# A change to a kernel

A Trainium2 kernel in raw Bass. Each change is traced through the code before it is run; then its result is given, and at the end why.

## The inputs

From the reference program:

~~~python
kernel_name = 'mk_recurrent_d1_jaxref_r2_4894c2'
_drawn_inputs = setup_inputs
def setup_inputs(seed: int=0):
    np.random.seed(seed)
    _w = jnp.asarray
    def _L0_attn_setup():
        import jax, jax.numpy as jnp
        import numpy as np
        LN_EPS = 1e-05
        key = jax.random.key(seed)
        ks = jax.random.split(key, 5)
        B, S, E, H = (4, 512, 512, 16)
        sd = E ** (-0.5)
        return {'x': jax.random.normal(ks[0], (B, S, E), jnp.float32), 'Wq': jax.random.normal(ks[1], (E, E), jnp.float32) * sd, 'Wk': jax.random.normal(ks[2], (E, E), jnp.float32) * sd, 'Wv': jax.random.normal(ks[3], (E, E), jnp.float32) * sd, 'bias_table': jax.random.normal(ks[4], (2 * S - 1, H), jnp.float32) * 0.02, 'ln_gamma': jnp.ones((E,), jnp.float32), 'ln_beta': jnp.zeros((E,), jnp.float32)}
    _L0_attn_in = _L0_attn_setup()
    def _L0_ffn_setup():
        import jax, jax.numpy as jnp
        import numpy as np
        import math
        BETA = 0.9
        THRESHOLD = 1.0
        NUM_STEPS = 5
        ALPHA = 2.0
        @jax.custom_vjp
        def spike_fn(u):
            return (u > 0).astype(u.dtype)
        def _spike_fwd(u):
            return (spike_fn(u), u)
        def _spike_bwd(u, g):
            s = jnp.pi / 2.0 * ALPHA * u
            return (g * (ALPHA / 2.0) / (1.0 + s * s),)
        spike_fn.defvjp(_spike_fwd, _spike_bwd)
        key = jax.random.key(seed)
        k1, k2, k3 = jax.random.split(key, 3)
        n_embd = 512
        x = jax.random.normal(k1, (4, 1024, n_embd), dtype=jnp.float32)
        W_fc = jax.random.normal(k2, (4 * n_embd, n_embd), dtype=jnp.float32) / math.sqrt(n_embd)
        W_proj = jax.random.normal(k3, (n_embd, 4 * n_embd), dtype=jnp.float32) / math.sqrt(4 * n_embd)
        return {'x': x, 'W_fc': W_fc, 'W_proj': W_proj}
    _L0_ffn_in = _L0_ffn_setup()
    _d = {'L0_attn_x': _L0_attn_in['x'], 'L0_attn_Wq': _L0_attn_in['Wq'], 'L0_attn_Wk': _L0_attn_in['Wk'], 'L0_attn_Wv': _L0_attn_in['Wv'], 'L0_attn_bias_table': _L0_attn_in['bias_table'], 'L0_attn_ln_gamma': _L0_attn_in['ln_gamma'], 'L0_attn_ln_beta': _L0_attn_in['ln_beta'], 'L0_ffn_W_fc': _L0_ffn_in['W_fc'], 'L0_ffn_W_proj': _L0_ffn_in['W_proj']}
    _x0 = _d['L0_attn_x']
    _d['L0_attn_x'] = jax.random.normal(jax.random.fold_in(jax.random.key(seed), 1), (8, 1024, 512), dtype=_x0.dtype)
    del _x0
    return _d
def setup_inputs(seed=0):
    import zlib
    import numpy as np
    out = dict(_drawn_inputs(seed))
    spreads = {'L0_attn_ln_gamma': (1.0, 0.2), 'L0_attn_ln_beta': (0.0, 0.1)}
    factors = {'L0_attn_Wq': 6.036, 'L0_attn_Wk': 5.863}
    for name, (base, spread) in spreads.items():
        noise = np.random.default_rng([zlib.crc32(name.encode()), seed]).standard_normal(out[name].shape)
        drawn = base * np.exp(spread * noise) if base else spread * noise
        out[name] = jnp.asarray(drawn.astype(out[name].dtype))
    for name, factor in factors.items():
        out[name] = (out[name] * factor).astype(out[name].dtype)
    return out
~~~

## The kernel

This version passes the check below. Parts that the changes do not touch are left out, as marked.

~~~python
import math
from contextlib import ExitStack
import numpy as np
import concourse.bass as bass
from concourse import mybir
ALU = mybir.AluOpType
ACT = mybir.ActivationFunctionType
F32 = mybir.dt.float32
F16 = mybir.dt.float16
BF16 = mybir.dt.bfloat16
I32 = mybir.dt.int32
AX = mybir.AxisListType.X
P = 128
BANK = 512
LN_EPS = 1e-5
STEPS = 5
BETA = 0.9
EXPONENT = 0x7F800000
EXP_LN_SET = 6
EB = 4
FB = 16
TERMS = ((0, 0), (0, 1), (1, 0))
def spike_thresholds():
    f = np.float32
    def spikes(y):
        mem, count = f(0.0), 0
        for _ in range(STEPS):
            mem = f(f(f(f(BETA) * mem) + y) - f(1.0 if mem > f(1.0) else 0.0))
            count += int(mem > f(1.0))
        return count
    found = []
    for n in range(1, STEPS + 1):
        low, high = f(0.0), f(2.0)
        while np.nextafter(low, high) < high:
            middle = f((low + high) / f(2.0))
            low, high = (low, middle) if spikes(middle) >= n else (middle, high)
        found.append(float(high))
    return found
def gate_steps():
    gates = [n / STEPS / (1.0 + math.exp(-n / STEPS)) for n in range(STEPS + 1)]
    return [b - a for a, b in zip(gates, gates[1:])]
def load_exp_ln_tables(nc, act):
    act.add_instruction(mybir.InstLoadActFuncSet(
        name=nc.get_next_instruction_name(), engine=mybir.EngineType.Activation,
        ins=[], outs=[], act_func_set_id=EXP_LN_SET))
def wait(eng, s, value):
    if not (isinstance(value, int) and value <= 0):
        eng.wait_ge(s, value)
class SpikingGate:
    def __init__(self, nc, ctx, d):
        self.nc, self.d = nc, d
        sem = lambda name: ctx.enter_context(nc.semaphore(name))
        sb = lambda name, shape: ctx.enter_context(nc.sbuf_tensor(name, shape, F32))
        self.recurrence_or_probs = sb("recurrence_or_probs", [P, 4, 4, 512])
        self.gate_or_tokens = sb("gate_or_tokens", [P, 12, 512])
        self.x_or_gate = sb("x_or_gate", [P, 4, 512])
        self.gamma_beta = sb("gamma_beta", [P, 2, 512])
        self.gamma, self.beta = self.gamma_beta[:, 0, :], self.gamma_beta[:, 1, :]
        self.y, self.spikes = self.recurrence_or_probs[:, 1], self.recurrence_or_probs[:, 2]
        self.product = self.spikes
        self.thresholds = spike_thresholds()
        self.further = gate_steps()
        self.gate = self.gate_or_tokens[:, 0:4]
        self.last_y = self.gate
        self.base = self.x_or_gate
        self.xT_first = self.gate_or_tokens[:, 4:12].rearrange("p a n -> p (a n)").bitcast(F16).rearrange(
            "p (a k s) -> p a k s", a=2, k=EB)
        self.y_ready = sem("y_ready")
        self.counted = sem("counted")
        self.gated = sem("gated")
        self.sig_done = sem("sig_done")
        self.norm_loaded = sem("norm_loaded")
        self.base_loaded = sem("base_loaded")
        self.multiplied = sem("multiplied")
        self.last_counted = sem("last_counted")
        self.gate_stored = sem("gate_stored")
    def load_base(self, eng, c):
        wait(eng, self.gate_stored, c * 32)
        eng.dma_start(self.base[:], self.d["x"].rearrange("(c t p) e -> c p t e", p=P, t=4)[c]).then_inc(self.base_loaded, 16)
    def multiply(self, c, t):
        pool, gate, product, done = self.nc.gpsimd, self.gate[:, t, :], self.product[:, t, :], (c * 4 + t) * 3
        if t == 0:
            pool.wait_ge(self.norm_loaded, 32)
            pool.wait_ge(self.base_loaded, c * 16 + 16)
        pool.wait_ge(self.gated, c * 4 + t + 1)
        self.nc.gpsimd.tensor_tensor(product, gate, self.beta, ALU.mult).then_inc(self.multiplied, 1)
        pool.wait_ge(self.multiplied, done + 1)
        self.nc.gpsimd.tensor_tensor(self.base[:, t, :], self.base[:, t, :], product, ALU.add).then_inc(self.multiplied, 1)
        pool.wait_ge(self.multiplied, done + 2)
        self.nc.gpsimd.tensor_tensor(gate, gate, self.gamma, ALU.mult).then_inc(self.multiplied, 1)
        pool.wait_ge(self.multiplied, done + 3)
    def last_step(self, n, gate):
        pool, NC = self.nc.gpsimd, self.d["x"].shape[0] // 512
        if n < 36:
            t, i, adds = n // 9, (n % 9 + 1) // 2, n % 9 and n % 9 % 2 == 0
            spare = self.last_y[:, 0, :] if t == 3 else gate[:, t + 1, :]
            if n == 0:
                pool.wait_ge(self.y_ready, NC * 4)
            if adds:
                self.nc.gpsimd.tensor_tensor(gate[:, t, :], gate[:, t, :], spare, ALU.add).then_inc(self.last_counted, 1)
            else:
                self.nc.gpsimd.tensor_scalar(spare if i else gate[:, t, :], self.last_y[:, t, :], self.thresholds[i],
                                             self.further[i], ALU.is_ge, ALU.mult).then_inc(self.last_counted, 1)
            pool.wait_ge(self.last_counted, n + 1)
        else:
            t, m = (n - 36) // 3, (n - 36) % 3
            if n == 36:
                pool.wait_ge(self.base_loaded, NC * 16)
            if m == 0:
                op = self.nc.gpsimd.tensor_tensor(self.last_y[:, t, :], gate[:, t, :], self.beta, ALU.mult)
            elif m == 1:
                op = self.nc.gpsimd.tensor_tensor(self.base[:, t, :], self.base[:, t, :], self.last_y[:, t, :], ALU.add)
            else:
                op = self.nc.gpsimd.tensor_tensor(gate[:, t, :], gate[:, t, :], self.gamma, ALU.mult)
            op.then_inc(self.multiplied, 1)
            pool.wait_ge(self.multiplied, (NC - 1) * 12 + n - 35)
    def store(self, eng, c, gate=None):
        eng.wait_ge(self.multiplied, c * 12 + 12)
        for name, tiles in (("gate", self.gate if gate is None else gate), ("base", self.base[:])):
            eng.dma_start(self.d[name].rearrange("(c t p) e -> c p t e", p=P, t=4)[c], tiles).then_inc(self.gate_stored, 16)
    def count_spikes(self, c, t, i):
        dve, y, spikes = self.nc.vector, self.y[:, t, :], self.spikes[:, t, :]
        if i == 0:
            dve.wait_ge(self.y_ready, c * 4 + t + 1)
            wait(dve, self.multiplied, c * 12)
            op = self.nc.vector.tensor_scalar(spikes, y, self.thresholds[0], None, ALU.is_ge)
        else:
            dve.wait_ge(self.counted, c * 20 + t * STEPS + i)
            op = self.nc.vector.scalar_tensor_tensor(spikes, y, self.thresholds[i], spikes, ALU.is_ge, ALU.add)
        op.then_inc(self.counted, 1)
    def gate_tile(self, c, t):
        dve, gate = self.nc.vector, self.gate[:, t, :]
        dve.wait_ge(self.sig_done, c * 12 + t * 3 + 3)
        self.nc.vector.scalar_tensor_tensor(gate, self.spikes[:, t, :], 1.0 / STEPS, gate,
                                            ALU.mult, ALU.mult).then_inc(self.gated, 1)
    def sigmoid(self, c, t, i):
        act, gate = self.nc.scalar, self.gate[:, t, :]
        if i == 0:
            act.wait_ge(self.counted, c * 20 + t * STEPS + STEPS)
            if t == 0:
                wait(act, self.gate_stored, c * 32)
            op = self.nc.scalar.activation(gate, self.spikes[:, t, :], ACT.Exp, scale=-1.0 / STEPS)
        else:
            act.wait_ge(self.sig_done, c * 12 + t * 3 + i)
            if i == 1:
                op = self.nc.scalar.activation(gate, gate, ACT.Ln, bias=1.0)
            else:
                op = self.nc.scalar.activation(gate, gate, ACT.Exp, scale=-1.0)
        op.then_inc(self.sig_done, 1)
HEADS = 16
HD = 32
HG = 4
S = 1024
TB = S // P
SLOT_STEPS = 16
SCALE = 512.0 ** -0.5
TW = S
TABLE_COLS = S - 1 + P
ROWS = 3 * HD
TILE_LAG = 3
WEIGH_LAG = 3
TURN_AT = {c * 8 + 5 + (c == 0) + h: (c + 1, 2 * h) for c in range(15) for h in range(2)}
FIRST_TILES = 2 * (SLOT_STEPS - TILE_LAG)
FIRST_QK_MID = {14 * 8 + 6: 1}
FIRST_QK_END = {14 * 8 + 5: 0, 14 * 8 + 6: 2, 14 * 8 + 7: 3}
SQUARE_AT = {14: (0, 0), 15: (1, 0), 16: (2, 0)}
QKV_AT = {22: 0, 23: 1, 30: 2}
QKV_LO_AT = {23: 0, 30: 1, 31: 2}
TURNS_AT = ({4: (0, 1), 5: (2, 3)}, {3: (0, 1), 4: (2, 3)})
TURNS_LO_AT = ({5: (0, 1), 6: (2, 3)}, {4: (0, 1), 5: (2, 3)})
GATES_AT = ({4: (0,), 5: (1,), 6: (2,)}, {4: (0,), 6: (1, 2)})
class FirstGroup:
    def __init__(self, nc, ctx):
        self.nc = nc
        sem = lambda name: ctx.enter_context(nc.semaphore(name))
        shared = ctx.enter_context(nc.sbuf_tensor("x_or_queries", [P, 3, 4, 512], F32))
        half = lambda i: shared[:, i].rearrange("p a n -> p (a n)").bitcast(F16)
        self.x_in, self.xn = shared[:, 0], shared[:, 1]
        self.xn_part = half(2).rearrange("p (a t n) -> p a t n", a=2, t=4)
        self.turns = shared[:, 0].rearrange("p a n -> p (a n)").rearrange("p (j t n) -> p j t n", j=4, t=2)
        self.turn_part = half(1).rearrange("p (a j t n) -> p a j t n", a=2, j=4, t=2)
        self.nat = half(0).rearrange("p (w a s) -> p w a s", w=2, a=2)
        self.qst = half(1).rearrange("p (j s) -> p j s", j=HG)
        self.kst = half(2).rearrange("p (j s) -> p j s", j=HG)
        self.ones_set = sem("first_ones_set")
        self.qk_ps = sem("qk_ps")
        self.qk_hi = sem("qk_hi")
        self.qk_read = sem("qk_read")
        self.stacked = [sem(f"stacked{j}") for j in range(HG)]
        self.nmax = ctx.enter_context(nc.sbuf_tensor("nmax", [P, 2, HG, TB], F32))
        self.den = ctx.enter_context(nc.sbuf_tensor("den", [P, 2, HG, TB], F32))
        self.lnd = ctx.enter_context(nc.sbuf_tensor("lnd", [P, 2, HG, 4], F32))
        self.sub = ctx.enter_context(nc.sbuf_tensor("sub", [P, 3, HG, 4], F32))
        self.unit = ctx.enter_context(nc.sbuf_tensor("unit", [P, HG, 4], F32))
        self.subT = ctx.enter_context(nc.sbuf_tensor("subT", [P, 2, 4, HG, HD], F16))
        self.sub_rows = ctx.enter_context(nc.sbuf_tensor("sub_rows", [P, 2, 512], F16))
        self.sub_set = sem("sub_set")
        self.ln_done = sem("ln_done")
        self.sub_step = sem("sub_step")
        self.rows_ps = sem("rows_ps")
        self.rows_read = sem("rows_read")
        self.rows_loaded = [sem(f"rows_loaded{i}") for i in range(2)]
        self.s_done = sem("s_done")
        self.max_done = sem("max_done")
        self.sum_done = sem("sum_done")
    def of_tile(self, i):
        return i % 16 // 4, i // 16 * 4 + i % 4
    def set_constants(self, pool):
        self.nc.gpsimd.memset(self.unit[:], 1.0).then_inc(self.sub_set, 1)
        self.nc.gpsimd.memset(self.subT[:], 0.0).then_inc(self.sub_set, 1)
        pool.wait_ge(self.sub_set, 2)
    def subtracted(self, pool, G, par, half):
        n, sub, step = G * 2 + half, self.sub, self.sub_step
        base = n * 6
        pool.wait_ge(self.ln_done, n + 1)
        wait(pool, self.rows_ps, n - 1)
        wait(pool, step, base)
        columns = lambda r: self.subT[:, half, :, :, r].rearrange("p q j -> p j q")
        self.nc.gpsimd.tensor_tensor(sub[:, 0], self.nmax[:, par, :, half * 4:half * 4 + 4], self.lnd[:, half],
                                     ALU.subtract).then_inc(step, 1)
        for r in range(2):
            pool.wait_ge(step, base + 2 * r + 1)
            self.nc.gpsimd.tensor_tensor(columns(r), sub[:, r], self.unit[:], ALU.mult).then_inc(step, 1)
            pool.wait_ge(step, base + 2 * r + 2)
            self.nc.gpsimd.tensor_tensor(sub[:, r + 1], sub[:, r], columns(r), ALU.subtract).then_inc(step, 1)
        pool.wait_ge(step, base + 5)
        self.nc.gpsimd.tensor_tensor(columns(2), sub[:, 2], self.unit[:], ALU.mult).then_inc(step, 1)
    def ln_sums(self, act, G, par, half):
        act.wait_ge(self.sum_done, G * 32 + half * 16 + 16)
        self.nc.scalar.activation(self.lnd[:, half], self.den[:, par, :, half * 4:half * 4 + 4], ACT.Ln).then_inc(self.ln_done, 1)
    def rows(self, pe, bank, identh, G, half):
        pe.wait_ge(self.sub_step, (G * 2 + half) * 6 + 6)
        for q in range(4):
            last = self.nc.tensor.matmul(bank[:, q * P:(q + 1) * P], self.subT[:, half, q].rearrange("p j r -> p (j r)"),
                                         identh[:], start=True, stop=True)
        last.then_inc(self.rows_ps, 1)
    def take_rows(self, dve, bank, G, half):
        dve.wait_ge(self.rows_ps, G * 2 + half + 1)
        wait(dve, self.rows_loaded[half], G * 64)
        self.nc.vector.tensor_copy(self.sub_rows[:, half, :], bank).then_inc(self.rows_read, 1)
    def load_rows(self, sp, qst, G, half):
        sp.wait_ge(self.rows_read, G * 2 + half + 1)
        for j in range(HG):
            sp.dma_start(qst[ROWS:ROWS + SUBTRACTED, j, half * 512:(half + 1) * 512],
                         self.sub_rows[j * HD:j * HD + SUBTRACTED, half, :]).then_inc(self.rows_loaded[half], 16)
    def stack(self, sp, nat, qst, kst):
        for j in range(HG):
            rows = slice(j * HD, (j + 1) * HD)
            for dst, at, src, part in ((qst, 0, 0, 0), (kst, 0, 1, 0), (qst, 1, 0, 0),
                                       (kst, 1, 1, 1), (qst, 2, 0, 1), (kst, 2, 1, 0)):
                sp.dma_start(dst[at * HD:(at + 1) * HD, j, :], nat[rows, src, part, :]).then_inc(self.stacked[j], 16)
PAIRS = FB // 2
HALF = 256
RINGW = 3
PRODUCTS = 7
FROM_A12, FROM_S2, FROM_S3, FROM_S1, FROM_S4, FROM_A22 = 1, 2, 3, 4, 5, 6
TURN_3, TURN_2, TURN_1, TURN_4 = 0, 1, 2, 3
def feed_forward(nc, d, w, spiking, first, NC):
    TURNED = 2 * 4 * EB * 16
    LAST = NC * PAIRS - 1
    with ExitStack() as ctx:
        sb = lambda name, shape, dt: ctx.enter_context(nc.sbuf_tensor(name, shape, dt))
        pt = lambda name, shape, dt: ctx.enter_context(nc.psum_tensor(name, shape, dt))
        sem = lambda name: ctx.enter_context(nc.semaphore(name))
        ident = w["ident"]
        y_ready = spiking.y_ready
        x_in, xn, xn_part = first.x_in, first.xn, first.xn_part
        turns = first.turns
        turn_part = first.turn_part
        xnT = sb("xnT_part", [P, 2, 2, EB, 512], F16)
        other = spiking.recurrence_or_probs[:, 0].rearrange("p a n -> p (a n)").bitcast(F16)
        xnS = [sb("xnS_part", [P, 2, 4, 2, HALF], F16),
               other.rearrange("p (a j k s) -> p a j k s", a=2, j=4, k=2)]
        stats = sb("stats", [P, 4, 6], F32)
        mv = sb("mv", [P, 4, 2], F32)
        rs = sb("rs", [P, 8, 4], F32)
        snap = sb("snap", [P, 3, HALF], F32)
        u = sb("u", [P, 2, 512], F32)
        hid = sb("hid", [P, 2, 512], F32)
        hid_part = sb("hid_part", [P, 4, 2, 512], F16)
        ones = sb("ones", [P, P], BF16)
        norms = sb("norms", [P, 12], F32)
        work = sb("work", [P, 24], F32)
        rows, known = d["tableT"].shape
        table = sb("table", [rows, d["table_ext"].shape[1]], F32)
        y = spiking.y
        ps_y = pt("ps_y", [P, 4, BANK], F32)
        ps_fc = pt("ps_fc", [P, 2, BANK], F32)
        ps_t = pt("ps_t", [P, 2, BANK], F32)
        s_first = xnT[:, NC % 2].rearrange("p a k n -> p (a k n)").bitcast(F32).rearrange("p (i s) -> p i s", i=2)
        first_bank = lambda k: (ps_t if k < 2 else ps_fc)[:, k % 2, :]
        sum_a, sum_b, sum_c = ps_fc[:, 0, :HALF], ps_fc[:, 1, :HALF], ps_fc[:, 1, HALF:]
        u11, u12, u21, u22 = u[:, 0, :HALF], u[:, 0, HALF:], u[:, 1, :HALF], u[:, 1, HALF:]
        loaded = [sem(f"loaded{n}") for n in range(11)]
        ones_set = sem("ones_set")
        ident_step = sem("ident_step")
        squared = sem("squared")
        summed = sem("summed")
        normed = [sem(f"normed{i}") for i in range(3)]
        rooted = [sem(f"rooted{i}") for i in range(3)]
        scale_step = [sem(f"scale_step{i}") for i in range(3)]
        inverted = sem("inverted")
        fc_largest = sem("fc_largest")
        fc_summed = sem("fc_summed")
        fc_hi = sem("fc_hi")
        fc_lo = sem("fc_lo")
        fc_stored = [sem(f"fc_stored{i}") for i in range(RINGW)]
        fc_loaded = [sem(f"fc_loaded{i}") for i in range(RINGW)]
        pr_hi = sem("pr_hi")
        pr_lo = sem("pr_lo")
# ... lines 311 to 353 left out
        def quarter(p, i, h):
            at = p % 2 * HALF + i * P
            return raw_fc[p // 2][:, 2 * h:2 * h + 2, at:at + P]
# ... lines 357 to 363 left out
        def made_into(p, m, part):
            if m == 0:
                return w["fc"][:, p % RINGW, 0:2, part]
            if m == 1:
                return w["fc"][:, p % RINGW, FROM_A22, part]
            return w["fc"][:, p % RINGW, 2 * m - 2:2 * m, part]
        SCALE_FC, SCALE_PR, SCALE_Q, SCALE_K, SCALE_V = 12, 13, 14, 15, 16
        FC, PROJ, QKV = 0, 1, 2
        STEPS_OF = (3, 4, 6)
        def square_of(n):
            if n < 4:
                return ring[:, n * 2048:(n + 1) * 2048]
            if n < 8:
                return flat(w["pr"][:, 1, 4 * (n - 4):4 * (n - 4) + 4, :]).bitcast(BF16)
            return flat(w["qkv"[n - 8]][:, 1]).bitcast(BF16)
        def made_in(s):
            return len(range(s, PAIRS, RINGW))
# ... lines 381 to 389 left out
            def load_x(c):
                if c == 1:
                    sp.wait_ge(xs_ps, 4)
                sp.dma_start(x_in[:], d["x"].rearrange("(c t p) e -> c p t e", p=P, t=4)[c]).then_inc(x_loaded, 16)
# ... lines 394 to 402 left out
            def load_qkv(m, name):
                sp.dma_start(raw_qkv[m], d[name].rearrange("(k p) n -> p k n", p=P)).then_inc(loaded[8 + m], 16)
# ... lines 405 to 518 left out
            def take_bank(i):
                if last_read[i]:
                    pe.wait_ge(*last_read[i])
# ... lines 522 to 655 left out
            def first_rows():
                pe.wait_ge(first.max_done, FIRST_TILES)
                first.rows(pe, ps_t[:, 0, :], w["identh"], 0, 0)
# ... lines 659 to 719 left out
            def square_piece(n):
                act.wait_ge(loaded[n], 16)
                nc.scalar.activation(square_of(n), flat(raw_fc[n] if n < 4 else raw_pr[n - 4]), ACT.Square).then_inc(squared, 1)
            def square_part(m, k):
                if k == 0:
                    act.wait_ge(loaded[8 + m], 16)
                nc.scalar.activation(square_of(8 + m)[:, k * BANK:(k + 1) * BANK], raw_qkv[m][:, k, :], ACT.Square).then_inc(squared, 1)
# ... lines 727 to 743 left out
            def store_quarters(p):
                act.wait_ge(fc_lo, p * 4 + 4)
                nc.scalar.dma_start(d["fc_made"][p], w["fc"][:, p % RINGW].rearrange("p i a k n -> p (i a k n)")).then_inc(fc_stored[p % RINGW], 16)
# ... lines 747 to 754 left out
            def projection_hi(f):
                if f == 0:
                    act.wait_ge(scale_step[PROJ], STEPS_OF[PROJ])
                nc.scalar.activation(w["pr"][:, 0, f, :], raw_pr[f // 4][:, f % 4, :], ACT.Copy,
                                     scale=work[:, SCALE_PR:SCALE_PR + 1]).then_inc(pr_hi, 1)
            def qkv_hi(m, k):
                if m == 0 and k == 0:
                    act.wait_ge(scale_step[QKV], STEPS_OF[QKV])
                c = SCALE_Q + m
                nc.scalar.activation(w["qkv"[m]][:, 0, k, :], raw_qkv[m][:, k, :], ACT.Copy, scale=work[:, c:c + 1]).then_inc(w_hi, 1)
            def root(c):
                act.wait_ge(stat_ready, c * 9 + 9)
                nc.scalar.activation(rs[:, 1, :], rs[:, 0, :], ACT.Ln).then_inc(var_logged, 1)
                act.wait_ge(var_logged, c + 1)
                nc.scalar.activation(rs[:, 2, :], rs[:, 1, :], ACT.Exp, scale=-0.5).then_inc(rstd_guess, 1)
            def first_hi(k):
                act.wait_ge(xt_ps, k + 1)
                nc.scalar.activation(xnT[:, 0, 0, k, :], first_bank(k), ACT.Copy).then_inc(xt_hi, 1)
            def first_turn_hi(j):
                act.wait_ge(xs_ps, j + 1)
                nc.scalar.activation(xnS[0][:, 0, j].rearrange("p k s -> p (k s)"), ps_y[:, j, :], ACT.Copy).then_inc(xs_hi, 1)
            def part_hi(c, t):
                act.wait_ge(xn_ready, c * 4 + t + 1)
                if t == 0:
                    wait(act, xt_turned, (c - 1) * TURNED)
                nc.scalar.activation(xn_part[:, 0, t, :], xn[:, t, :], ACT.Copy).then_inc(xn_hi, 1)
            def turned_hi(c, j):
                if j == 0:
                    act.wait_ge(turns_made, c * 4 + 4)
                    act.wait_ge(xn_lo, c * 4)
                nc.scalar.activation(turn_part[:, 0, j], turns[:, j], ACT.Copy).then_inc(turn_hi, 1)
# ... lines 786 to 794 left out
            def fetch_x(c):
                act.wait_ge(turn_lo, (c - 1) * 4)
                nc.scalar.dma_start(x_in[:], d["x"].rearrange("(c t p) e -> c p t e", p=P, t=4)[c]).then_inc(x_loaded, 16)
# ... lines 798 to 821 left out
            def snapshot(n, i):
                act.wait_ge(multiplied, n * PRODUCTS + (1, 3, 5)[i])
                if n:
                    act.wait_ge(combined, (n - 1) * 3 + (1, 3, 2)[i])
                nc.scalar.activation(snap[:, i, :], sum_a, ACT.Copy).then_inc(snapped, 1)
            def take_sum(n):
                act.wait_ge(multiplied, n * PRODUCTS + 6)
                wait(act, sq_done, 2 * n - 1)
                nc.scalar.activation(u12, sum_a, ACT.Copy).then_inc(snapped, 1)
# ... lines 831 to 968 left out
        def _(dve):
            def largest(which, c, bank):
                nc.vector.tensor_reduce(norms[:, c:c + 1], bank, AX, ALU.max).then_inc(normed[which], 1)
            def largest_fc(q):
                dve.wait_ge(summed, q + 1)
                nc.vector.tensor_reduce(norms[:, 8 + q:9 + q], ps_y[:, q, :], AX, ALU.max).then_inc(fc_largest, 1)
            def at_least(which, columns):
                dve.wait_ge(normed[which], len(columns))
                for c in columns:
                    nc.vector.tensor_scalar(norms[:, c:c + 1], norms[:, c:c + 1], 1e-18, None, ALU.max).then_inc(normed[which], 1)
# ... lines 979 to 985 left out
            def quarters_lo(p, m):
                dve.wait_ge(fc_hi, p * 4 + m + 1)
                nc.vector.scalar_tensor_tensor(made_into(p, m, 1), made_from(p, m), work[:, SCALE_FC:SCALE_FC + 1], made_into(p, m, 0),
                                               ALU.mult, ALU.subtract).then_inc(fc_lo, 1)
            def projection_lo(f):
                dve.wait_ge(pr_hi, f + 1)
                nc.vector.scalar_tensor_tensor(w["pr"][:, 1, f, :], raw_pr[f // 4][:, f % 4, :], work[:, SCALE_PR:SCALE_PR + 1],
                                               w["pr"][:, 0, f, :], ALU.mult, ALU.subtract).then_inc(pr_lo, 1)
            def qkv_lo(m, k):
                c = SCALE_Q + m
                dve.wait_ge(w_hi, m * 4 + k + 1)
                nc.vector.scalar_tensor_tensor(w["qkv"[m]][:, 1, k, :], raw_qkv[m][:, k, :], work[:, c:c + 1], w["qkv"[m]][:, 0, k, :],
                                               ALU.mult, ALU.subtract).then_inc(w_lo, 1)
            def scale_fc():
                dve.wait_ge(fc_largest, 4)
                largest(FC, 0, norms[:, 8:12])
                at_least(FC, (0,))
                powers_of_two(FC, 8, 1, 2)
                dve.wait_ge(scale_step[FC], 2)
                nc.vector.tensor_scalar(work[:, SCALE_FC:SCALE_FC + 1], work[:, 17:18], 4.0, None, ALU.mult).then_inc(scale_step[FC], 1)
            def scale_proj():
                dve.wait_ge(summed, 8)
                largest(PROJ, 1, ps_t[:, 0, :])
                at_least(PROJ, (1,))
                powers_of_two(PROJ, 9, 1, 2)
                nc.vector.tensor_tensor(work[:, 21:22], work[:, 8:9], work[:, 8:9], ALU.mult).then_inc(scale_step[PROJ], 1)
                dve.wait_ge(scale_step[PROJ], 3)
                nc.vector.tensor_scalar(work[:, SCALE_PR:SCALE_PR + 1], work[:, 18:19], 256.0, None, ALU.mult).then_inc(scale_step[PROJ], 1)
                nc.vector.scalar_tensor_tensor(w["unscale"][:, 0:1], work[:, 21:22], 1.0 / (16.0 * 256.0), work[:, 9:10],
                                               ALU.mult, ALU.mult).then_inc(scale_step[PROJ], 1)
            def scale_qkv():
                at_least(QKV, (4, 5, 2))
                dve.wait_ge(normed[QKV], 6)
                nc.vector.reciprocal(norms[:, 6:7], norms[:, 4:5]).then_inc(inverted, 1)
                dve.wait_ge(inverted, 1)
                nc.vector.tensor_tensor(norms[:, 3:4], norms[:, 5:6], norms[:, 6:7], ALU.mult).then_inc(normed[QKV], 1)
            def spread_qkv():
                powers_of_two(QKV, 10, 2, 3)
                nc.vector.tensor_copy(work[:, SCALE_Q:SCALE_Q + 1], work[:, 11:12]).then_inc(scale_step[QKV], 1)
                nc.vector.tensor_copy(w["unscale"][:, 1:2], work[:, 10:11]).then_inc(scale_step[QKV], 1)
                dve.wait_ge(scale_step[QKV], 2)
                nc.vector.tensor_copy(work[:, SCALE_V:SCALE_V + 1], work[:, 19:20]).then_inc(scale_step[QKV], 1)
                nc.vector.tensor_copy(work[:, SCALE_K:SCALE_K + 1], work[:, 20:21]).then_inc(scale_step[QKV], 1)
            def grow_table():
                dve.wait_ge(table_loaded, 16)
                nc.vector.tensor_copy(table[:, known:], table[:, known - 1:known].broadcast_to([rows, table.shape[1] - known])
                                      ).then_inc(table_grown, 1)
            def statistics(c, t):
                if t == 0:
                    dve.wait_ge(x_loaded, c * 16 + 16)
                wait(dve, stat_ready, (c - 1) * 9 + t + 5)
                nc.vector.bn_stats(stats[:, t, :], x_in[:, t, :]).then_inc(stat_ready, 1)
            def variances(c):
                wait(dve, xn_ready, c * 4)
                dve.wait_ge(stat_ready, c * 9 + 4)
                nc.vector.memset(rs[:, 7, :], 0.0)
                for t in range(4):
                    nc.vector.bn_aggr(mv[:, t, :], stats[:, t, :]).then_inc(stat_ready, 1)
                dve.wait_ge(stat_ready, c * 9 + 8)
                wait(dve, newton, c * 4)
                nc.vector.tensor_scalar(rs[:, 0, :], mv[:, :, 1], LN_EPS, None, ALU.add).then_inc(stat_ready, 1)
            def refine(c):
                dve.wait_ge(rstd_guess, c + 1)
                nc.vector.tensor_tensor(rs[:, 3, :], rs[:, 2, :], rs[:, 2, :], ALU.mult).then_inc(newton, 1)
                dve.wait_ge(newton, c * 4 + 1)
                nc.vector.tensor_tensor(rs[:, 4, :], rs[:, 3, :], rs[:, 0, :], ALU.mult).then_inc(newton, 1)
                dve.wait_ge(newton, c * 4 + 2)
                nc.vector.tensor_scalar(rs[:, 5, :], rs[:, 4, :], -0.5, 1.5, ALU.mult, ALU.add).then_inc(newton, 1)
                dve.wait_ge(newton, c * 4 + 3)
                nc.vector.tensor_tensor(rs[:, 6, :], rs[:, 5, :], rs[:, 2, :], ALU.mult).then_inc(newton, 1)
            def normalise(c, t):
                if t == 0:
                    dve.wait_ge(newton, c * 4 + 4)
                    if c == 1:
                        dve.wait_ge(xt_ps, 4)
                        dve.wait_ge(turns_made, 4)
                    wait(dve, xs_ps, c * 4)
                nc.vector.tensor_scalar(xn[:, t, :], x_in[:, t, :], mv[:, t, 0:1], rs[:, 6, t:t + 1],
                                        ALU.subtract, ALU.mult).then_inc(xn_ready, 1)
            def first_lo(k):
                dve.wait_ge(xt_hi, k + 1)
                nc.vector.tensor_tensor(xnT[:, 0, 1, k, :], first_bank(k), xnT[:, 0, 0, k, :], ALU.subtract).then_inc(xt_lo, 1)
            def first_turn_lo(j, n):
                dve.wait_ge(xs_hi, n + 1)
                nc.vector.tensor_tensor(xnS[0][:, 1, j].rearrange("p k s -> p (k s)"), ps_y[:, j, :],
                                        xnS[0][:, 0, j].rearrange("p k s -> p (k s)"), ALU.subtract).then_inc(xs_lo, 1)
            def part_lo(c, t):
                dve.wait_ge(xn_hi, (c - 1) * 4 + t + 1)
                if t == 0:
                    wait(dve, xt_turned, (c - 1) * TURNED)
                nc.vector.tensor_tensor(xn_part[:, 1, t, :], xn[:, t, :], xn_part[:, 0, t, :], ALU.subtract).then_inc(xn_lo, 1)
            def turned_lo(c, j):
                dve.wait_ge(turn_hi, (c - 1) * 4 + j + 1)
                nc.vector.tensor_tensor(turn_part[:, 1, j], turns[:, j], turn_part[:, 0, j], ALU.subtract).then_inc(turn_lo, 1)
            def first_qk_lo(q):
                which, half = q // 2, q % 2
                dve.wait_ge(first.qk_hi, q + 1)
                nc.vector.scalar_tensor_tensor(first.nat[:, which, 1, half * 512:(half + 1) * 512], ps_t[:, q % 2, :],
                                               SCALE if which == 0 else 1.0, first.nat[:, which, 0, half * 512:(half + 1) * 512],
                                               ALU.mult, ALU.subtract).then_inc(first.qk_read, 1)
            def first_max(n, s):
                i = (n - LAST + PAIRS - 2) * 4 + s
                if not 0 <= i < FIRST_TILES:
                    return
                j, st = first.of_tile(i)
                dve.wait_ge(first.s_done, i + 1)
                if i == 0:
                    dve.wait_ge(multiplied, (NC - 1) * PAIRS * PRODUCTS)
                    dve.wait_ge(xt_stored, (NC - 1) * 32)
                wait(dve, first.sum_done, i - 1)
                nc.vector.tensor_scalar(s_first[:, i % 2, :], ps_t[:].rearrange("p a n -> p (a n)"), -1.0, None, ALU.mult, ALU.min,
                                        accum_out=first.nmax[:, 0, j, st:st + 1]).then_inc(first.max_done, 1)
            def first_rows_read():
                first.take_rows(dve, ps_t[:, 0, :], 0, 0)
            def square(nf):
                if nf < 0:
                    return
                f = nf % 2
                if f:
                    dve.wait_ge(combined, nf // 2 * 3 + 3)
                else:
                    dve.wait_ge(combined, nf // 2 * 3 + 1)
                    dve.wait_ge(snapped, nf // 2 * 4 + 4)
                wait(dve, hi_done, nf - 1)
                wait(dve, lo_done, nf - 1)
                nc.vector.scalar_tensor_tensor(hid[:, f, :], u[:, f, :], 0.0, u[:, f, :], ALU.max, ALU.mult).then_inc(sq_done, 1)
            def hid_lo(nf):
                if nf < 0:
                    return
                f = nf % FB
                dve.wait_ge(hi_done, nf + 1)
                nc.vector.tensor_tensor(hid_part[:, f % 4, 1, :], hid[:, f % 2, :], hid_part[:, f % 4, 0, :],
                                        ALU.subtract).then_inc(lo_done, 1)
            def combine(n, i):
                out, bank, m = ((u11, sum_b, 0), (u22, sum_c, 2), (u21, sum_c, 1))[i]
                dve.wait_ge(multiplied, n * PRODUCTS + (2, 4, 7)[i])
                dve.wait_ge(snapped, n * 4 + (1, 3, 2)[i])
                nc.vector.tensor_tensor(out, bank, snap[:, m, :], ALU.add).then_inc(combined, 1)
            def count(n, q):
                c, p = n // PAIRS, n % PAIRS
                if c == 0 or not 2 <= p < 6:
                    return
                spiking.count_spikes(c - 1, p - 2, q)
            def step(n):
                c, p = n // PAIRS, n % PAIRS
                ahead, late = c < NC - 1, c == 0
                square(2 * n - 1)
                first_max(n - 1, 3)
                if ahead and p == 0 + late:
                    statistics(c + 1, 0)
                count(n, 0)
                if ahead and p == 3 + late:
                    part_lo(c + 1, 2)
                if c and p == 7:
                    spiking.gate_tile(c - 1, 3)
                combine(n, 0)
                hid_lo(2 * n - 2)
                first_max(n, 0)
                if 1 <= n <= PAIRS:
                    projection_lo(2 * n - 2)
                    projection_lo(2 * n - 1)
                if ahead and p == 0 + late:
                    for t in range(1, 4):
                        statistics(c + 1, t)
                if ahead and p == 1 + late:
                    refine(c + 1)
                    normalise(c + 1, 0)
                    normalise(c + 1, 1)
                count(n, 1)
                if ahead and p == 2 + late:
                    part_lo(c + 1, 0)
                if ahead and p == 3 + late:
                    part_lo(c + 1, 3)
                if c and p in GATES_AT[ahead]:
                    for t in GATES_AT[ahead][p]:
                        spiking.gate_tile(c - 1, t)
                count(n, 2)
                if n in QKV_LO_AT:
                    for k in range(3):
                        qkv_lo(QKV_LO_AT[n], k)
                hid_lo(2 * n - 1)
                first_max(n, 1)
                if n < PAIRS - 1:
                    quarters_lo(n + 1, 0)
                if ahead and p == 1 + late:
                    normalise(c + 1, 2)
                count(n, 3)
                combine(n, 1)
                if ahead and p == 0 + late:
                    variances(c + 1)
                if n < PAIRS - 1:
                    for m in range(1, 4):
                        quarters_lo(n + 1, m)
                if ahead and p == 1 + late:
                    normalise(c + 1, 3)
                count(n, 4)
                if ahead and p == 2 + late:
                    part_lo(c + 1, 1)
                if ahead and p in TURNS_LO_AT[c > 0]:
                    for j in TURNS_LO_AT[c > 0][p]:
                        turned_lo(c + 1, j)
                if n in QKV_LO_AT:
                    qkv_lo(QKV_LO_AT[n], 3)
                if n in FIRST_QK_MID:
                    first_qk_lo(FIRST_QK_MID[n])
                if n == 2 * PAIRS + 1:
                    for m in range(2):
                        dve.wait_ge(summed, 9 + m)
                        largest(QKV, *((4, ps_t[:, 1, :]), (5, ps_t[:, 0, :]))[m])
                if n == 2 * PAIRS + 2:
                    dve.wait_ge(summed, 11)
                    largest(QKV, 2, ps_t[:, 1, :])
                    scale_qkv()
                if n == 2 * PAIRS + 4:
                    spread_qkv()
                square(2 * n)
                first_max(n, 2)
                combine(n, 2)
                if n == 0:
                    scale_proj()
                if n in FIRST_QK_END:
                    first_qk_lo(FIRST_QK_END[n])
            nc.vector.memset(ones[:], 1.0).then_inc(ones_set, 1)
            for t in range(4):
                statistics(0, t)
            variances(0)
            refine(0)
            for t in range(4):
                normalise(0, t)
            largest_fc(0)
            largest_fc(1)
            first_lo(0)
            first_lo(1)
            largest_fc(2)
            first_lo(2)
            first_lo(3)
            largest_fc(3)
            scale_fc()
            for m in range(4):
                quarters_lo(0, m)
            for n, j in enumerate((TURN_2, TURN_3, TURN_1, TURN_4)):
                first_turn_lo(j, n)
            grow_table()
            for n in range(LAST + 1):
                step(n)
            square(2 * LAST + 1)
            hid_lo(2 * LAST)
            hid_lo(2 * LAST + 1)
            first_rows_read()
SUBTRACTED = 3
VALUES = {0: (0, 0), 2: (0, 1), 4: (1, 0), 6: (1, 1)}
QUERY_KEYS = {12: (0, 0), 14: (0, 1), 16: (1, 0), 18: (1, 1), 20: (2, 0), 22: (2, 1), 24: (3, 0), 26: (3, 1)}
SUM_VALUES, ROWS_1, ROWS_0, OUT_1, OUT_0 = 8, 10, 27, 28, 30
LAST_OUT_1, LAST_OUT_0, LAST_STATISTICS = 20, 23, {24: 0, 25: 1, 26: 2, 27: 3}
ADDED_LATE = 3
STATISTICS = {0: 0, 1: 1, 2: 2, 3: 3}
ROUNDS, NEWTON, HALF_EXPONENT = 3, {19: 0, 20: 1, 21: 2}, 1.8352578702531598e-20
NORMALISE = ({21: 0, 23: 1}, {19: 2, 21: 3})
LAST_NORMALISE = {1: 2, 3: 3}
LAST_GATE = {(-1, 1): range(0, 9), (0, 11): range(9, 12), (0, 12): range(12, 15), (1, 9): range(15, 18), (1, 10): range(18, 21),
             (1, 11): range(21, 24), (1, 12): range(24, 27), (2, 9): range(27, 30), (2, 10): range(30, 33), (2, 11): range(33, 36),
             (2, 12): range(36, 39), (3, 9): range(39, 42), (3, 10): range(42, 45), (3, 11): range(45, 48)}
CONSTS = 1 + TB - 1
FIRST_VALUES = {h: (h // 4, h // 2 % 2, h % 2) for h in range(8)}
LOG_0 = 11
PROBS = 4
RING = 3
AHEAD = 2 * (SLOT_STEPS - TILE_LAG)
def attention(nc, d, w, spiking, first, NB):
    NG = 4 * NB
    NC = 2 * NB
    with ExitStack() as ctx:
        sb = lambda name, shape, dt: ctx.enter_context(nc.sbuf_tensor(name, shape, dt))
        pt = lambda name, shape, dt: ctx.enter_context(nc.psum_tensor(name, shape, dt))
        sem = lambda name: ctx.enter_context(nc.semaphore(name))
        xT = sb("xT", [P, 2, EB, S], F16)
        toep = sb("toep", [P, 2, HG, TW], F32)
        qst = [first.qst, sb("qst", [P, HG, S], F16)]
        kst = [first.kst, sb("kst", [P, HG, S], F16)]
        nat = first.nat
        val = sb("val", [P, 2, TB, P], F32)
        prob = spiking.recurrence_or_probs
        s_sb = sb("s_sb", [P, 4, S], F32)
        nmax, den = first.nmax, first.den
        identh = w["identh"]
        outT = sb("outT", [P, 2, 512], F32)
        tok = spiking.gate_or_tokens
        before_key = sb("before_key", [P, TB, TB], F32)
        far = sb("far", [P, HG], F32)
        prefix = sb("prefix", [P, 2, TB], F32)
        gate_t = spiking.x_or_gate
        base_t = sb("base_t", [P, 4, 512], F32)
        fst = sb("fst", [P, 2, 4, 6], F32)
        fmv = sb("fmv", [P, 2, 4, 2], F32)
        frs = sb("frs", [P, 2, 8, 4], F32)
        s_ps = pt("s_ps", [P, RING, S], F32)
        acc = pt("acc", [P, BANK], F32)
        misc = pt("misc", [P, BANK], F32)
        consts = sem("consts")
        kst_ones = sem("kst_ones")
        const_loaded = sem("const_loaded")
        xt_loaded = [sem(f"xt_loaded{i}") for i in range(2)]
        stacked = first.stacked
        toep_loaded = [sem(f"toep_loaded{i}") for i in range(2)]
        qk_ps, qk_hi, qk_read = first.qk_ps, first.qk_hi, first.qk_read
        v_ps = sem("v_ps")
        v_read = sem("v_read")
        sub_step, rows_read, rows_loaded = first.sub_step, first.rows_read, first.rows_loaded
        s_done, max_done, sum_done = first.s_done, first.max_done, first.sum_done
        st_done = sem("st_done")
        p_done = sem("p_done")
        pv_done = sem("pv_done")
        biased = sem("biased")
        late_biased = sem("late_biased")
        last_loaded = [sem(f"last_loaded{i}") for i in range(4)]
        pre_ps = sem("pre_ps")
        pre_read = sem("pre_read")
        acc_read = sem("acc_read")
        tr_ps = sem("tr_ps")
        tr_read = sem("tr_read")
        fin_stat = sem("fin_stat")
        fin_log = sem("fin_log")
        fin_bits = sem("fin_bits")
        fin_guess = sem("fin_guess")
        fin_newton = sem("fin_newton")
        fin_centred = sem("fin_centred")
        fin_norm = sem("fin_norm")
        fin_loaded = [sem(f"fin_loaded{i}") for i in range(4)]
        out_stored = [sem(f"out_stored{i}") for i in range(3)]
        block = ctx.enter_context(nc.Block())
        def slots(eng, slot):
            slot(-1, 3)
            for hg in range(HG):
                slot(0, hg)
            for b in range(1, NB - 1):
                for hg in range(HG):
                    slot(b, hg)
            for hg in range(HG):
                slot(NB - 1, hg)
        class Slot:
            def __init__(self, b, hg):
                self.b, self.hg = b, hg
                self.g = b * HG + hg
                fixed = isinstance(b, int)
                self.main = not fixed or self.g >= 0
                self.scores = not fixed or -1 <= self.g < NG - 1
                self.project = not fixed or self.g < NG - 2
                self.prev = not fixed or self.g >= 1
                self.par = hg % 2
                self.next_b, self.next_hg = (b, hg + 1) if hg < 3 else (b + 1, 0)
                self.ahead_hg = (hg + 2) % HG
                self.new_batch = hg == 2 and self.project
                self.values = {}
                if self.g == 0:
                    self.values = FIRST_VALUES
                elif self.scores and self.main:
                    self.values = {h: (self.g + 1, c, part) for h, (c, part) in VALUES.items()}
                self.last = self.g == NG - 1
                self.out_1, self.out_0 = (LAST_OUT_1, LAST_OUT_0) if self.last else (OUT_1, OUT_0)
                self.finish = b >= 1
                self.done, self.step = (b - 1) * 2 + hg // 2, hg % 2
                self.normalise = LAST_NORMALISE if self.last else NORMALISE[self.step]
            def tiles(self, k):
                if k < TILE_LAG:
                    return (self.g, self.par, 2 * (k + SLOT_STEPS - TILE_LAG)) if self.main else None
                return (self.g + 1, 1 - self.par, 2 * (k - TILE_LAG)) if self.scores and self.main else None
# ... lines 1352 to 1358 left out
        def toep_uses(b, hg):
            return b * 2 + hg // 2 + 1
        def before(b, hg):
            return (b, hg - 1) if hg else (b - 1, 3)
        LAST_TILE = NG * 32 - 1 - AHEAD
        def tile_item(n):
            return n if n < AHEAD else 2 * n - AHEAD + 1
        def pair_item(m):
            return AHEAD + m + min(m, LAST_TILE + 1)
        def item_buffer(x):
            return x % 2 if x < AHEAD else x % RING
# ... lines 1370 to 1382 left out
        def bias_width(k):
            return min(512, (k % 8 + 1) * P - k // 8 * 512)
        def add_count(g, k):
            return g * 12 + (k + 1 if k < 8 else k - 3)
        def added_late(g, k):
            return isinstance(g, int) and g == NG - 1 and k >= ADDED_LATE
        def prelude_bank(n):
            return (misc, 0, spiking.xT_first) if n % 2 else (s_ps[:, RING - 1, :BANK], 1, spiking.xT_first)
        def last_weighed(b, hg, h):
            k = h // 2 - WEIGH_LAG
            return (b, hg, k) if k >= 0 else (*before(b, hg), SLOT_STEPS + k)
# ... lines 1394 to 1403 left out
            def load_tile(n):
                wait(sp, fin_norm, n - 3)
                for dst, name in ((gate_t, "gate"), (base_t, "base")):
                    sp.dma_start(dst[:, n % 4, :], tiles(name)[n]).then_inc(fin_loaded[n % 4], 16)
            def store_tile(F, t):
                sp.wait_ge(fin_norm, F * 4 + t + 1)
                sp.dma_start(tiles("out")[F * 4 + t], tok[:, (F + 1) % 3 * 4 + t, :]).then_inc(out_stored[F % 3], 16)
                if F < 2 * NB - 2:
                    load_tile(F * 4 + t + 4)
            def load_last():
                sp.wait_ge(sum_done, NG * 32)
                for t in range(4):
                    for name, at in (("gate", 0), ("base", 512)):
                        sp.dma_start(s_sb[:, t, at:at + 512], tiles(name)[NC * 4 - 4 + t]).then_inc(last_loaded[t], 16)
# ... lines 1418 to 1470 left out
            def take_misc(spare=0):
                if last_use[spare]:
                    pe.wait_ge(*last_use[spare])
# ... lines 1474 to 1512 left out
            def rows(G, half):
                take_misc()
                first.rows(pe, misc, identh, G, half)
                last_use[0] = (rows_read, G * 2 + half + 1)
# ... lines 1517 to 1603 left out
            def exp_pair(s, k, second):
                m = s.g * 32 + 2 * k + second
                act.wait_ge(st_done, m + 1)
                wait(act, pv_done, s.g * SLOT_STEPS + k - PROBS + 1)
                nc.scalar.activation(prob[:, k % PROBS, 2 * second:2 * second + 2, :].rearrange("p j n -> p (j n)"),
                                     s_ps[:, item_buffer(pair_item(m)), :], ACT.Exp).then_inc(p_done, 1)
# ... lines 1610 to 1621 left out
            def take_last():
                F, hg = 2 * NB - 1, HG - 1
                act.wait_ge(tr_ps, NG * 2)
                nc.scalar.activation(tok[:, (F + 1) % 3 * 4:(F + 1) % 3 * 4 + 4, hg * P:(hg + 1) * P],
                                     misc[:].rearrange("p (q e) -> p q e", q=4), ACT.Copy).then_inc(tr_read, 1)
# ... lines 1627 to 1671 left out
            def take_v(g, c):
                dve.wait_ge(v_ps, g * 2 + c + 1)
                wait(dve, pv_done, (g - 1) * SLOT_STEPS - 4 * (1 - c))
                nc.vector.tensor_scalar(val[:, g % 2, c * 4:c * 4 + 4, :].rearrange("p a n -> p (a n)"), misc[:],
                                        w["unscale"][:, 1:2], None, ALU.mult).then_inc(v_read, 1)
            def take_values(s):
                dve.wait_ge(const_loaded, 64)
                dve.wait_ge(pre_ps, s.g + 1)
                nc.vector.tensor_scalar(prefix[:, s.par, :], misc[:, :TB], far[:, s.hg:s.hg + 1], None,
                                        ALU.mult).then_inc(pre_read, 1)
# ... lines 1682 to 1871 left out
def attention_gated_by_spikes(nc, x, fcT, prT, qT, kT, vT, tableT, gamma, beta, out):
    tokens = x.shape[0]
    xnT = nc.dram_tensor("xnT", [tokens // 512, 2, EB * P, 512], F16).ap()
    fc_made = nc.dram_tensor("fc_made", [PAIRS, P, PRODUCTS * 2 * 2 * P], F16).ap()
    gate = nc.dram_tensor("gate", [tokens, EB * P], F32).ap()
    base = nc.dram_tensor("base", [tokens, EB * P], F32).ap()
    table_ext = nc.dram_tensor("table_ext", [tableT.shape[0], TABLE_COLS], F32).ap()
    table_rows = nc.dram_tensor("table_rows", [tableT.shape[0], P, TABLE_COLS], F32).ap()
    d = dict(x=x, fcT=fcT, prT=prT, qT=qT, kT=kT, vT=vT, tableT=tableT, gamma=gamma, beta=beta,
             table_ext=table_ext, table_rows=table_rows, xnT=xnT, fc_made=fc_made, gate=gate, base=base, out=out)
    with ExitStack() as ctx:
        sb = lambda name, shape, dt: ctx.enter_context(nc.sbuf_tensor(name, shape, dt))
# ... lines 1884 to 1889 left out
        with ExitStack() as stage:
            w["fc"] = stage.enter_context(nc.sbuf_tensor("w_fc", [P, RINGW, PRODUCTS, 2, 2, P], F16))
            w["pr"] = stage.enter_context(nc.sbuf_tensor("w_pr", [P, 2, FB, 512], F16))
            feed_forward(nc, d, w, spiking, first, tokens // 512)
        attention(nc, d, w, spiking, first, tokens // S)
def kernel(**inputs):
# ... lines 1896 to 1912 left out
    for name, a in laid_out.items():
        a = _np.ascontiguousarray(a)
        arrays[name] = a
        args.append(nc.dram_tensor(name, a.shape, _mybir.dt.from_np(a.dtype), kind="ExternalInput").ap())
    tokens, width = laid_out["in_x"].shape
    args.append(nc.dram_tensor("result", (tokens, width), _mybir.dt.float32, kind="ExternalOutput").ap())
# ... lines 1919 to 1922 left out
~~~

## The check

Each version is built for the chip and then run in the instruction-level simulator with its race detector on. The run must end, and the outputs must be finite and agree with the reference within bounds. A version can fail by a data race, a semaphore race, a deadlock, NaN or inf, wrong values, a read of memory that it has not written, or a refusal by the build. The simulator fills memory that was never written with NaN and refuses most reads of bytes that still belong to an earlier tile. The race detector takes semaphore waits and drains, with what follows from them, as order. Queue order serves between TensorE's matmuls and transposes, except in the row-tile case below; on another engine it does not order a compute instruction's write after an earlier compute instruction's read, whatever the distance. It also counts as data races, when nothing orders them, two engines on one PSUM bank and 32-partition quadrant, reads included; two matmuls from different row tiles of one tiling mode into one bank and quadrant; and two Pool instructions in which different Q7 cores both read or both write the same 16 partitions, the cores being counted from each operand's start partition. A wait on an engine's compute instruction covers its earlier compute instructions. Most reads of SBUF or PSUM bytes last written under another tensor's name are refused, padding included.

## Change 1, to the kernel above

~~~diff
--- before.py
+++ after.py
@@ -167,7 +167,9 @@
 QKV_AT = {22: 0, 23: 1, 30: 2}
 QKV_LO_AT = {23: 0, 30: 1, 31: 2}
 TURNS_AT = ({4: (0, 1), 5: (2, 3)}, {3: (0, 1), 4: (2, 3)})
-TURNS_LO_AT = ({5: (0, 1), 6: (2, 3)}, {4: (0, 1), 5: (2, 3)})
+TURNS_LO_EARLY = ({7: 3}, {6: 3})
+TURNS_LO_MID = ({6: 1}, {5: 1})
+TURNS_LO_LATE = ({5: 0, 6: 2}, {4: 0, 5: 2})
 GATES_AT = ({4: (0,), 5: (1,), 6: (2,)}, {4: (0,), 6: (1, 2)})
 class FirstGroup:
     def __init__(self, nc, ctx):
@@ -1134,6 +1136,10 @@
                 if ahead and p == 0 + late:
                     statistics(c + 1, 0)
                 count(n, 0)
+                if n - 1 in QKV_LO_AT:
+                    qkv_lo(QKV_LO_AT[n - 1], 3)
+                if ahead and p in TURNS_LO_EARLY[c > 0]:
+                    turned_lo(c + 1, TURNS_LO_EARLY[c > 0][p])
                 if ahead and p == 3 + late:
                     part_lo(c + 1, 2)
                 if c and p == 7:
@@ -1141,6 +1147,8 @@
                 combine(n, 0)
                 hid_lo(2 * n - 2)
                 first_max(n, 0)
+                if n in QKV_LO_AT:
+                    qkv_lo(QKV_LO_AT[n], 0)
                 if 1 <= n <= PAIRS:
                     projection_lo(2 * n - 2)
                     projection_lo(2 * n - 1)
@@ -1159,18 +1167,19 @@
                 if c and p in GATES_AT[ahead]:
                     for t in GATES_AT[ahead][p]:
                         spiking.gate_tile(c - 1, t)
+                if ahead and p in TURNS_LO_MID[c > 0]:
+                    turned_lo(c + 1, TURNS_LO_MID[c > 0][p])
                 count(n, 2)
                 if n in QKV_LO_AT:
-                    for k in range(3):
-                        qkv_lo(QKV_LO_AT[n], k)
+                    qkv_lo(QKV_LO_AT[n], 1)
                 hid_lo(2 * n - 1)
                 first_max(n, 1)
                 if n < PAIRS - 1:
                     quarters_lo(n + 1, 0)
                 if ahead and p == 1 + late:
                     normalise(c + 1, 2)
+                combine(n, 1)
                 count(n, 3)
-                combine(n, 1)
                 if ahead and p == 0 + late:
                     variances(c + 1)
                 if n < PAIRS - 1:
@@ -1181,11 +1190,10 @@
                 count(n, 4)
                 if ahead and p == 2 + late:
                     part_lo(c + 1, 1)
-                if ahead and p in TURNS_LO_AT[c > 0]:
-                    for j in TURNS_LO_AT[c > 0][p]:
-                        turned_lo(c + 1, j)
+                if ahead and p in TURNS_LO_LATE[c > 0]:
+                    turned_lo(c + 1, TURNS_LO_LATE[c > 0][p])
                 if n in QKV_LO_AT:
-                    qkv_lo(QKV_LO_AT[n], 3)
+                    qkv_lo(QKV_LO_AT[n], 2)
                 if n in FIRST_QK_MID:
                     first_qk_lo(FIRST_QK_MID[n])
                 if n == 2 * PAIRS + 1:
~~~

### Trace

1. The hunks, in the diff's order.
   - Constants: `TURNS_LO_AT` gives way to `TURNS_LO_EARLY`, `TURNS_LO_MID` and `TURNS_LO_LATE`. These are tables of j indexed by `c > 0`, then p.
   - After `count(n, 0)`: a deferred `qkv_lo(..., 3)` keyed on n-1 and an EARLY `turned_lo`. They touch `w_lo`, `turn_lo`, `w["qkv"][:, 1]` and `turn_part[:, 1]`.
   - After `first_max(n, 0)`: `qkv_lo(m, 0)`.
   - After the gates: a MID `turned_lo`.
   - After `count(n, 2)`: only `qkv_lo(m, 1)`; further down `combine(n, 1)` goes ahead of `count(n, 3)`, touching `u22`, `combined` and `counted`.
   - After `part_lo(c + 1, 1)`: one LATE `turned_lo`, then `qkv_lo(m, 2)` instead of k=3.

2. Is every `turned_lo` still made once, with j ascending? `turned_lo` increments the single counter `turn_lo`, so a consumer's number means the j-th only if the order holds.
   - c=0 (index 0): step 5 late j=0, step 6 mid j=1, step 6 late j=2, step 7 early j=3.
   - c=1 to 14 (index 1): p=4 late j=0, p=5 mid j=1, p=5 late j=2, p=6 early j=3.
   - c=15: `ahead = c < NC - 1` is false with NC = 8192/512 = 16, so none.

   That is four per chunk in the order 0,1,2,3, and the total is unchanged at 60. Each stays inside its own chunk c, so the argument c+1 is right.

3. Is every `qkv_lo` made once, in order of m*4+k? `QKV_LO_AT = {23: 0, 30: 1, 31: 2}`.
   - Step 23: (0,0), (0,1), (0,2). Step 24: (0,3).
   - Step 30: (1,0), (1,1), (1,2). Step 31: first (1,3), since n-1=30, then (2,0), (2,1), (2,2).
   - Step 32: (2,3).

   In step 31 the deferred call stands above the `qkv_lo(..., 0)` site, so `w_lo` counts 1 to 12 in the old order. Step 32 exists, since LAST = 16*8-1 = 127.

4. Do the earlier k=0 sites wait on something ACT produces later? `dve.wait_ge(w_hi, m * 4 + k + 1)` needs 1, 5 and 9 at steps 23, 30 and 31. `QKV_AT = {22: 0, 23: 1, 30: 2}` names ACT's rounds one step or more ahead for each m. The new site follows `combine(n, 0)`, which waits `snapped` n*4+1, so ACT has already entered step n. Exact positions in ACT's step are in the left-out `after_*` parts.

5. Do the `qkv_lo` writes hit the squares that share `w["qkv"][:, 1]` (`square_of(8 + m)`)? PE reads those for the column sums. DVE itself waits `summed` 9 and 10 at step 17 and 11 at step 18, before any `qkv_lo` at 23 or later. The overwrite is ordered by those waits.

6. Can `turned_lo` write `turn_part[:, 1, j]` while `xn` in the same bytes is still read? `turn_part` is `half(1)`, and `xn` is `shared[:, 1]`. From chunk 1 on, its readers are DVE's `part_lo`, ACT's `part_hi` and the maker of the turns. `turned_hi` at j=0 waits `turns_made` c*4+4 and `xn_lo` c*4; `turned_lo` waits `turn_hi` (c-1)*4+j+1. Thus even DVE's own earlier reads are covered by a semaphore chain rather than by queue position. The chain travels with each call.

7. What of the buffer behind `turns`, which is `x_in`? `fetch_x(c)` waits `turn_lo` (c-1)*4, the count after j=3 of chunk c-1. With j=3 late, the new DMA simply starts later and cannot overwrite turn 3. `statistics` waits `x_loaded`, so the data is still there when read.

8. Could that `fetch_x` wait close a cycle, since ACT's queue blocks on it? For chunk 0, j=3 now stands in DVE step 7 after `square(13)`; `count(7, 0)` does nothing, since p=7 is outside 2..5.
   - To get there DVE needs `combine(6, 2)`, `square(12)` with `snapped` 28, and `square(13)` with `combined` 21, `hi_done` 12 and `lo_done` 12.
   - `hi_done` 12 is `hid_hi(11)`, already needed by `hid_lo(11)` in step 6.

   So an ACT that blocks after `take_sum(6)` is still reached by DVE. A cycle needs `fetch_x` before `take_sum(6)`; its call site is not printed. For c>0 the same holds with p=6, where `count` is also empty.

9. Could PE's use of the turns close a cycle? `TURN_AT` gives, for c=0, step 6 with turns from j=0 and step 7 with turns from j=2; for c≥1, p=5 and p=6. The new availability is:
   - j=0 by the end of the step before;
   - j=1 in the middle of PE's own step, after `combine(n, 0)` with `multiplied` n*7+2;
   - j=2 by the end of that step;
   - j=3 early in the next, before that step's `combine(n, 0)`.

   If PE waited for j=1 ahead of its second product of the step, DVE could not get to the MID site, and both would stop. The PE lines that use the turns are left out, so no such wait is shown. For j=3 the EARLY site needs no product of its own step, so it is safe wherever PE waits within it. Only j=1 remains open.

10. Does DVE reach the MID site otherwise? In step 6, c=0, it needs `hid_lo(10)`, `combine(6, 0)` and `projection_lo(10)` and `(11)` with `pr_hi` 12, plus `quarters_lo` earlier on. None of these names `turn_lo`. At p=5 for c≥1, `GATES_AT[True]` has keys 4 and 6 only, so no gate stands in front; `count(n, 1)` waits on DVE's own `counted`.

11. `combine(n, 1)` ahead of `count(n, 3)`: is `u22` free? It overwrites half of `u[:, 1]`, read by DVE's `square(2n-1)`. The check does not take DVE's queue order as ordering a write after an earlier instruction's read, so a wait or an explicit drain must order it. `hid_lo(2n-1)`, still in front, waits `hi_done` 2n, which follows the square whose `hid` that cast reads (the body of `hid_hi` is left out). For c=0, where no count runs, that chain already carried it; the moved count supplied none of it.

12. Does ACT depend on `count(n, 3)` before the snapshot that `combine(n, 1)` awaits? `sigmoid` at i=0 waits `counted` c*20+t*5+5, the fifth count, and `count(n, 4)` was behind `combine(n, 1)` before as well. No new edge. `count(n, 3)` and `count(n, 4)` still carry their `counted` waits, so the read of `spikes` after its write is ordered. `combined` keeps the order 0,1,2.

13. Legality and initialisation: all moved calls use the same operands in SBUF, 128 partitions, hi part written by ACT before the waited count. The moved `combine` takes one PSUM and one SBUF input, as the Trainium skill allows for Vector, with the same `multiplied` wait as before. No new memory or semaphore appears. No printed line still names `TURNS_LO_AT`.

14. Weighing: counts, order and overwrite hazards close. The riskiest new access is `turned_lo` of j=1 at MID; its data is protected by `turn_hi`, and its only exposure is a deadlock against an unprinted PE wait. The printed lines show no cycle, so the forecast is a pass, with deadlock as the remaining possibility.

Verdict before the run: it passes the check (chance of passing: 77 in 100).

### Result

The version deadlocked.

~~~text
DeadlockException: Deadlock detected!
simulate(): machine quiescent with 10 timeline(s) still parked — deadlock:
  Core 0: DVE waits for ACT, ACT waits for DVE.
  Core 0: DVE is stuck at I-20609 (TensorScalarPtr, kernel.py:1085): qk_hi (Sem111) is 0 and must be >= 1. ACT I-16019 (Activation, kernel.py:805) would add 1, but ACT is stuck at it; 127 more instructions would add to it.
  Core 0: ACT is stuck at I-16019 (Activation, kernel.py:805): turn_lo (Sem186) is 59 and must be >= 60. DVE I-20615 (TensorTensor, kernel.py:1081) would add 1, but comes 3 instructions after I-20609, where DVE is stuck.
  Core 0: PE is stuck at I-11580 (EventSemaphore, just before kernel.py:532): qk_read (Sem112) is 0 and must be >= 1. DVE I-20609 (TensorScalarPtr, kernel.py:1085) would add 1, but DVE is stuck at it; 127 more instructions would add to it.
  Core 0: PL is stuck at I-1469 (TensorTensor, kernel.py:86): gated (Sem102) is 53 and must be >= 54. DVE I-20622 (TensorScalarPtr, kernel.py:134) would add 1, but comes 7 instructions after I-20609, where DVE is stuck; 6 more instructions would add to it.
  Core 0: SP is stuck at I-840 (EventSemaphore, just before kernel.py:253): qk_read (Sem112) is 0 and mu
~~~

## Trying a fix

DVE stands at a `qk_hi` wait for 1, which is `first_qk_lo(0)`: `FIRST_QK_END` puts it at the end of step 14*8+5 = 117. ACT would raise `qk_hi`, but waits for `turn_lo` 60, likely because `first.nat` shares `half(0)` with `turns`; the ACT line is left out. Fourteen earlier chunks give 56, and j=0, 1 and 2 at c=14 give 59. The sixtieth, j=3, now comes from `TURNS_LO_EARLY` at p=6, step 118, behind `first_qk_lo(0)`. Before the change it stood in step 117 ahead of it. PE and PL wait on DVE; SP's line is cut. With ACT's wait for `turn_lo` 60 left as it is, the repair must put chunk 15's j=3 before `first_qk_lo(0)`. Its old place after j=2 keeps the order, and c=0 to 13, with no `first_qk_lo` in front of their EARLY site, keep EARLY.

~~~diff
--- before.py
+++ after.py
@@ -1139,5 +1139,5 @@
                 if n - 1 in QKV_LO_AT:
                     qkv_lo(QKV_LO_AT[n - 1], 3)
-                if ahead and p in TURNS_LO_EARLY[c > 0]:
+                if c < NC - 2 and p in TURNS_LO_EARLY[c > 0]:
                     turned_lo(c + 1, TURNS_LO_EARLY[c > 0][p])
                 if ahead and p == 3 + late:
@@ -1193,4 +1193,6 @@
                 if ahead and p in TURNS_LO_LATE[c > 0]:
                     turned_lo(c + 1, TURNS_LO_LATE[c > 0][p])
+                    if c == NC - 2 and p == 5:
+                        turned_lo(c + 1, 3)
                 if n in QKV_LO_AT:
                     qkv_lo(QKV_LO_AT[n], 2)
~~~

At c=14 `turn_lo` reaches 60 in step 117, before `first_qk_lo(0)`, so ACT can raise `qk_hi`. The call is made once, after j=2, and the total stays 60. Its `turn_hi` wait for 60 stood at this place in the passing version, which speaks against a new cycle. What remains is a fault in steps 118 to 127, where the swapped `combine` and `count` run for the last chunk; their waits are unchanged, so a pass is likely. Chance of passing: 89 in 100.

The patched version passed the check.

The pass confirms that a sixtieth `turn_lo` increment ahead of `first_qk_lo(0)` frees ACT; the patched version was not run on a chip. The patch cures the fault and gives up only the EARLY place of chunk 15's j=3, while chunks 1 to 14 keep theirs. The reason given for ACT's wait is a guess at a left-out line, marked as likely; the run does not test it.

## Why change 1 failed

The rule: an increment must not stand behind a wait on its own engine that another engine can satisfy only after that increment. Before the change, `{4: (0, 1), 5: (2, 3)}` made all four turns before `FIRST_QK_END` in step 117. ACT's wait covers the buffer as a whole, though `nat[:, 0, 0, :512]`, likely its first write, lies over turn 0 alone.

A chip run of the failing version would hang too (not run): the Trainium skill gives ACT and DVE strict FIFO queues and lists unsatisfiable semaphore waits as a cause of hangs.

The trace in hindsight. Step 8 went wrong. It tested only `fetch_x` as the ACT instruction behind `turn_lo`, then closed chunks above 0 with "For c>0 the same holds with p=6, where `count` is also empty". It never ran the end of step 117, where `if n in FIRST_QK_END` calls `first_qk_lo(0)` before DVE can enter step 118.

Step 7 listed `x_in` as the buffer behind `turns` but not `nat`, the third view of `shared[:, 0]`. Those printed views show that the writes of `nat` must follow the `turned_lo` reads, the query half lying over turns 0 and 1 and the key half over turns 2 and 3; that the first write asks for the full 60 is known from the message alone.

Step 9 weighed PE's waits alone; taken as a verdict on the site, "it is safe wherever PE waits within it" and "Only j=1 remains open" are false for c=14. The j=1 MID site, named riskiest in step 14, stands in the patched version. Step 14's "The printed lines show no cycle" holds as written, since ACT's wait for 60 is on a left-out line; its forecast of a pass was wrong. The total of 60 in step 2 was right, and steps 3 and 11 hold.

To carry over. When a semaphore increment moves later on its engine, list every wait that the engine meets in between, the special steps near the last chunk included, and ask whether the instruction that satisfies each wait may itself wait, directly or through another engine, for the moved increment, as is likely where its results go into the buffer which the moved instruction reads.
